# A change to a kernel

A Trainium2 kernel in raw Bass. Each change is traced through the code before it is run; then its result is given, and at the end why.

## The inputs

From the reference program:

~~~python
kernel_name = 'mk_seq_postln_d1_jaxref_r4_5f08f1'
~~~

The reference program's inputs, by name, type and shape:

~~~text
L0_attn_x: float32 [2, 2048, 256]
L0_attn_w_in: float32 [256, 1288]
L0_attn_conv_w: float32 [768, 4]
L0_attn_conv_b: float32 [768]
L0_attn_dt_bias: float32 [8]
L0_attn_a_log: float32 [8]
L0_attn_d_skip: float32 [8]
L0_attn_norm_w: float32 [512]
L0_attn_w_out: float32 [512, 256]
L0_attn_w_fc: float32 [256, 1024]
L0_attn_w_proj: float32 [1024, 256]
L0_ffn_w1_w: float32 [1024, 256]
L0_ffn_w1_s: float32 [1024]
L0_ffn_w2_w: float32 [1024, 256]
L0_ffn_w2_s: float32 [1024]
L0_ffn_h1_w: float32 [1024, 1024]
L0_ffn_h1_s: float32 [1024]
L0_ffn_h2_w: float32 [1024, 1024]
L0_ffn_h2_s: float32 [1024]
L0_ffn_w3_w: float32 [256, 1024]
L0_ffn_w3_s: float32 [256]
~~~

## The kernel

This version passes the check below. Parts that the changes do not touch are left out, as marked.

~~~python
from contextlib import ExitStack
import concourse.bass as bass
from concourse import mybir
F32 = mybir.dt.float32
F32R = mybir.dt.float32r
I32 = mybir.dt.int32
BF16 = mybir.dt.bfloat16
ALU = mybir.AluOpType
ACT = mybir.ActivationFunctionType
AX = mybir.AxisListType
P = 128
TILE = 512
CH = TILE // P
D = 256
KD = D // P
INNER = 512
KI = INNER // P
HEADS = 8
# ... lines 19 to 23 left out
PROJ = 2 * INNER + 2 * P + HEADS
HID = 4 * D
KH = HID // P
# ... lines 27 to 30 left out
FAR = 1e30
# ... lines 32 to 57 stand in the diff
TAIL = orders([f"fc{j}" for j in range(3, KH)], [])
ACT_BANKS, DVE_BANKS = 2, 3
# ... lines 60 to 62 left out
FFN_COLS = {"w1": (0, KD, HID), "w2": (KD * HID, KD, HID), "h1": (2 * KD * HID, KH, HID),
            "h2": ((2 * KD + KH) * HID, KH, HID), "w3": ((2 * KD + 2 * KH) * HID, KH, D)}
FFN_WORDS = (2 * KD + 2 * KH) * HID + KH * D
CHECKS = 4
class Where:
    def __init__(self, orders, i, before):
        self.orders = orders
        self.first = [sum(len(o[n]) for o in before) for n in range(3)]
        self.base = [f + len(o) * i for f, o in zip(self.first, orders)]
    def act(self, name):
        return self.base[0] + self.orders[0].index(name)
    def dve(self, name):
        return self.base[1] + self.orders[1].index(name)
# ... lines 76 to 79 left out
    def dve_bank(self, name):
        return ACT_BANKS + (self.first[1] + self.orders[1].index(name)) % DVE_BANKS
# ... lines 82 to 88 stand in the diff
    SEQ_TILES = seq_len // TILE
    PIECE = FFN_WORDS // TILES
    HALVES = 2
    PART = PIECE // HALVES
# ... lines 93 to 96 left out
    w_last = Where(LAST, 0, (HEAD, FIRST) + (LOOP,) * (TILES - 2))
    w_tail = Where(TAIL, 0, (HEAD, FIRST) + (LOOP,) * (TILES - 2) + (LAST,))
    ctx = ExitStack()
    with ctx:
        def sb(name, shape, dt=F32, into=ctx):
            return into.enter_context(nc.sbuf_tensor(name, shape, dt))
        def sem(name):
            return ctx.enter_context(nc.semaphore(name))
# ... lines 105 to 129 left out
        rows = lambda ap, at: (ap.rearrange("n f -> (n f)")[bass.ds(at, TILE * D)]
# ... lines 131 to 136 stand in the diff
        lowsum = sb("lowsum", [P, TILES * CHECKS])
        w_in_hi, w_in_lo = sb("w_in_hi", [P, KD, PROJ], F32R), sb("w_in_lo", [P, KD, PROJ], F32R)
        w1_sb, w2_sb = (w[:].rearrange("p k n -> p (k n)")[:, 0:KD * HID].rearrange("p (k n) -> p k n", k=KD)
                        for w in (w_in_hi, w_in_lo))
        x_in = sb("x_in", [P, CH, D])
        scale = sb("scale", [P, 4, KH])
        s_params = sem("params_loaded")
        s_masks = sem("masks_ready")
        s_stage = [sem(f"{n}_staged") for n in ("w_in", "w_out", "w_fc", "w_proj")]
        s_nw = sem("w_out_scaled")
        s_whi = sem("weight_hi_ready")
        s_wlo = sem("weight_lo_ready")
# ... lines 149 to 153 left out
        def load_ffn(sp, name, dst, s):
            at, k, n = FFN_COLS[name]
            sp.dma_start(dst[:].bitcast(F32), raw[:, at:at + k * n].rearrange("p (k n) -> p k n", k=k)).then_inc(s, 16)
        a_ctx = ctx.enter_context(ExitStack())
        A = lambda name, shape, dt=F32: sb(name, shape, dt, a_ctx)
# ... lines 159 to 165 stand in the diff
        w_fc_hi, w_fc_lo = A("w_fc_hi", [P, KD, HID], F32R), A("w_fc_lo", [P, KD, HID], F32R)
        w_pj_hi, w_pj_lo = A("w_pj_hi", [P, KH, D], F32R), A("w_pj_lo", [P, KH, D], F32R)
        conv_w_sb, conv_b_sb = A("conv_w_sb", [P, MC, TAPS]), A("conv_b_sb", [P, MC])
        dt_bias_b, neg_a, dskip_b = A("dt_bias_b", [P, HEADS]), A("neg_a", [P, HEADS]), A("dskip_b", [P, HEADS])
# ... lines 170 to 181 stand in the diff
        a = a4[:, 0, :]
        dec = A("dec", [P, 3, CH * HEADS])
        stat = A("stat", [P, 9, CH])
        ssx, lnx, rsx, ssy, lny, rsy, ssh, lnh, r2h = (stat[:, i, :] for i in range(9))
        bn, mv, rsv = A("bn", [P, CH, 6]), A("mv", [P, 3, CH]), A("rsv", [P, CH])
        cum_l, cum_s = A("cum_l", [P, P], F32R), A("cum_s", [P, P], F32R)
        to_l, from_s = A("to_l", [P, HEADS, P], F32R), A("from_s", [P, CH, P], F32R)
        E = A("E", [P, 2, HEADS, P])
        GB = A("GB", [P, 2, 2 * P])
        xt, u, ud, y = (A(n, [P, 2, INNER]) for n in ("xt", "u", "ud", "y"))
        S = A("S", [P, 2, INNER])
        tmp = A("tmp", [P, INNER])
        half = tmp[:, 0:P]
# ... lines 195 to 197 left out
        MB = 3
# ... lines 199 to 204 left out
        st_bank = banks[5]
        pj_banks = banks[6:8]
        staged = [(xp[:].rearrange("p m n -> p (m n)")[:, 0:KD * PROJ], w_in_hi, w_in_lo, w_in),
                  (x1[:].rearrange("p c n -> p (c n)"), w_out_hi, w_out_lo, w_out),
                  (E[:].rearrange("p b h n -> p (b h n)"), w_fc_hi, w_fc_lo, w_fc),
                  (chk_xh[:, 0:KH * D], w_pj_hi, w_pj_lo, w_proj)]
# ... lines 211 to 220 stand in the diff
        s_di = sem("dve_item_ready")
        s_dd = sem("dve_item_drained")
# ... lines 223 to 228 stand in the diff
        s_start = sem("halo_and_state_cleared")
        s_own = sem("own_masks_ready")
        s_chi = sem("sum_hi_ready")
        s_clo = sem("sum_lo_ready")
# ... lines 233 to 244 left out
        s_cum = sem("sums_to_chunk_middle_ready")
# ... lines 246 to 256 left out
        s_as = sem("act_step")
# ... lines 258 to 270 stand in the diff
                def load_half(n, at):
                    ge(sp, s_sum, 2 * n)
                    sp.dma_start(chk, w_ffn[:, bass.ds(at, PART)]).then_inc(s_chk, 16)
                def copy_piece(at):
                    sp.dma_start(raw[:, bass.ds(at, PIECE)], w_ffn[:, bass.ds(at, PIECE)]).then_inc(s_raw, 16)
                def store_x1(t, at):
                    sp.wait_ge(s_x1, CH * t + CH)
# ... lines 278 to 283 stand in the diff
                    if s is s_stage[0]:
                        for dst, src in ((a_log_b, a_log.partition_broadcast(P)),
                                         (dt_bias_b, dt_bias.partition_broadcast(P)),
# ... lines 287 to 302 stand in the diff
                        store_x1(i - 2, at_out)
                    if at_x is not None:
                        load_x(i + 2, at_x)
# ... lines 306 to 328 stand in the diff
            @block.tensor
            def _(pe):
                def three(o, hi, lo, rhi, rlo, first, last):
                    pe.matmul(o, lo, rhi, start=first, stop=False, skip_group_check=True)
                    pe.matmul(o, hi, rlo, start=False, stop=False, skip_group_check=True)
                    return pe.matmul(o, hi, rhi, start=False, stop=last, skip_group_check=True)
                def act_item(w, name):
                    pe.wait_ge(s_ad, w.act(name) + 1)
                    return banks[w.act_bank(name)]
                def dve_item(w, name):
                    pe.wait_ge(s_dd, w.dve(name) + 1)
# ... lines 340 to 352 stand in the diff
                    for k in range(KD):
# ... lines 354 to 372 stand in the diff
                    tok = slice(c * P, (c + 1) * P)
# ... lines 374 to 385 stand in the diff
                    b = act_item(w, f"xt{c}")
                    pe.wait_ge(s_xc, MC * i + MC - 1)
                    for m in range(KI):
                        last = pe.transpose(b[:, m * P:(m + 1) * P], xc[:, m, tok], ident[:])
                    last.then_inc(s_ai, 1)
                def turn_b(w, i, c):
                    tok = slice(c * P, (c + 1) * P)
                    b = act_item(w, f"gb{c}")
                    pe.wait_ge(s_xc, MC * i + MC)
                    pe.transpose(b[:, P:2 * P], xc[:, KI, tok], ident[:])
                    pe.matmul(b[:, 0:P], xc[:, KI, tok], xc[:, KI + 1, tok], start=True, stop=True,
# ... lines 397 to 415 stand in the diff
                    pe.wait_ge(s_sup, CH * i + c + 1)
                    pe.matmul(b[:], xc[:, KI + 1, tok], S[:, c % 2, :], start=True, stop=True).then_inc(s_di, 1)
# ... lines 418 to 420 left out
                    for n in range(HEADS):
# ... lines 422 to 427 stand in the diff
                    pe.wait_ge(s_y, CH * i + c + 1)
                    for k in range(KI):
                        last = pe.transpose(b[:, k * P:(k + 1) * P], y[:, c % 2, k * P:(k + 1) * P], ident[:])
                    last.then_inc(s_di, 1)
                def out_rows(w, i, c):
                    b = dve_item(w, f"wo{c}")
                    dve_drained(w, f"yT{c}")
                    for k in range(KI):
                        last = three(b[:, 0:D], yT_hi[:, k, :], yT_lo[:, k, :],
                                     w_out_hi[:, k, :], w_out_lo[:, k, :], k == 0, k == KI - 1)
                    last.then_inc(s_di, 1)
# ... lines 439 to 454 left out
                def proj(i, j):
# ... lines 456 to 458 left out
                    for c in range(CH):
                        tok = slice(c * P, (c + 1) * P)
                        o = pj_banks[c // 2][:, (c % 2) * D:(c % 2 + 1) * D]
                        last = three(o, m_hi[:, j % MB, tok], m_lo[:, j % MB, tok], w_pj_hi[:, j, :],
                                     w_pj_lo[:, j, :], j == 0 and c % 2 == 0, j == KH - 1)
                    last.then_inc(s_pj, 1)
                def iteration(w, i, mlp, more):
                    turn_x(w, i, 0)
# ... lines 467 to 473 stand in the diff
                    main(w, i, 0)
                    if mlp:
# ... lines 476 to 489 left out
                    if mlp:
# ... lines 491 to 504 stand in the diff
                        fc(w, 7)
                    turn_x(w, i, 3)
# ... lines 507 to 519 stand in the diff
                    main(w, i, 3)
# ... lines 521 to 528 left out
                    if more:
                        z_rows(w, 0)
# ... lines 531 to 537 stand in the diff
                        z_rows(w, 3)
                    fc(w, 0, w)
                    fc(w, 1)
# ... lines 541 to 556 stand in the diff
                with pe.Fori(2, TILES - 1) as i:
# ... lines 558 to 566 left out
            def _(act):
# ... lines 568 to 571 left out
                def item(w, name):
                    act.wait_ge(s_ai, w.act(name) + 1)
                    return banks[w.act_bank(name)]
                def hi_part(w, name, dst):
                    act.wait_ge(s_di, w.dve(name) + 1)
                    nc.scalar.activation(dst, banks[w.dve_bank(name)][:], ACT.Copy).then_inc(s_hi, 1)
                def x_rms(step, t):
                    act.wait_ge(s_x, 16 * t + 16)
                    for c in range(CH):
# ... lines 581 to 590 stand in the diff
                        ge(act, s_halo, t)
# ... lines 592 to 600 stand in the diff
                    step.link(nc.scalar.activation(e_dt, ab_dt, ACT.Exp, scale=-1.0))
# ... lines 602 to 612 left out
                def rows(w, i, c):
                    b = item(w, f"xt{c}")
                    if c >= 2:
                        act.wait_ge(s_u, 3 * (CH * i + c - 1))
                    nc.scalar.activation(xt[:, c % 2, :], b[:], ACT.Copy).then_inc(s_ad, 1)
                def scores(w, i, c):
                    b = item(w, f"gb{c}")
                    if c >= 2:
                        act.wait_ge(s_si, CH * i + c - 1)
# ... lines 622 to 633 stand in the diff
                    for dst, r in ((cum_l, slice(0, P // 2)), (cum_s, slice(P // 2, P))):
                        nc.scalar.activation(dst[r, :], st_bank[r, 0:P], ACT.Copy).then_inc(s_chi, 1)
# ... lines 636 to 674 left out
                def iteration(w, i, before, more):
                    mlp = before is not None
# ... lines 677 to 679 left out
                    if mlp:
# ... lines 681 to 689 stand in the diff
                    if more:
# ... lines 691 to 708 left out
                        fc_square(w, i - 1, 5)
# ... lines 710 to 722 stand in the diff
                    rows(w, i, 3)
# ... lines 724 to 769 left out
                act.preload_act_table_set(LOG_EXP)
# ... lines 771 to 783 stand in the diff
# ... lines 784 to 808 left out
            def _(pool):
                pool.memset(ident[:], 0.0).then_inc(s_masks, 1)
                pool.memset(ones[:], 1.0).then_inc(s_masks, 1)
# ... lines 812 to 818 stand in the diff
                pool.affine_select(out=tri_le[:], in_=ones[:], compare_op=ALU.is_ge, fill=0.0, base=0,
                                   pattern=[[1, P]], channel_multiplier=-1).then_inc(s_masks, 1)
                pool.affine_select(out=tri_gt[:], in_=ones[:], compare_op=ALU.is_gt, fill=0.0, base=0,
                                   pattern=[[-1, P]], channel_multiplier=1).then_inc(s_masks, 1)
# ... lines 823 to 830 stand in the diff
                    st, hi, lo, _ = staged[n]
                    pool.wait_ge(s_wlo, n)
# ... lines 833 to 836 left out
                def decay_operands(w, t):
                    pool.wait_ge(s_clo, 2 * t + 2)
                    if w is None:
# ... lines 840 to 846 stand in the diff
                    nc.gpsimd.tensor_tensor(
                        from_s[:], cum_s[:].bitcast(F32).unsqueeze(1).broadcast_to([P, CH, P]),
                        own_chunk[:].unsqueeze(2).broadcast_to([P, CH, P]), ALU.mult).then_inc(s_dop, 1)
# ... lines 850 to 857 left out
                def rows(w, i, c):
                    b = c % 2
                    hs = slice(c * HEADS, (c + 1) * HEADS)
                    pool.wait_ge(s_ad, w.act(f"xt{c}") + 1 + ACT_BANKS)
                    if c >= 2:
                        pool.wait_ge(s_si, CH * i + c - 1)
                    nc.gpsimd.tensor_tensor(heads(u[:, b, :]), heads(xt[:, b, :]), bc(dt[:, hs]),
# ... lines 865 to 871 stand in the diff
                        pool.wait_ge(s_rsy, CH * i + c - 1)
                        pool.wait_ge(s_di, w.dve(f"yT{c - 2}") + 1)
                    nc.gpsimd.tensor_tensor(heads(y[:, b, :]), heads(xt[:, b, :]), bc(dskip_b[:]),
                                            ALU.mult).then_inc(s_u, 1)
# ... lines 876 to 881 stand in the diff
                    rows(w, i, 0)
# ... lines 883 to 911 left out
            def _(dve):
# ... lines 913 to 920 left out
                def item(w, name):
                    dve.wait_ge(s_di, w.dve(name) + 1)
                    return banks[w.dve_bank(name)]
                def lo_part(w, name, hi, lo):
                    dve.wait_ge(s_hi, w.hi(name) + 1)
# ... lines 926 to 938 stand in the diff
                        for m in ms:
                            if tap == 0:
                                dve.wait_ge(s_ad, w.act(f"xbc{m}") + 1 + ACT_BANKS)
# ... lines 942 to 946 left out
                            if tap == TAPS - 2:
# ... lines 948 to 957 stand in the diff
                    step.link(nc.vector.tensor_tensor(r_dt, e_dt, c_dt, ALU.subtract))
# ... lines 959 to 965 left out
                def sums_lo(t):
                    dve.wait_ge(s_chi, 2 * t + 2)
                    for n, dst in enumerate((cum_l, cum_s)):
                        r = slice(n * 64 + 32, n * 64 + 64)
                        nc.vector.tensor_tensor(dst[r, :], st_bank[r, 0:P], dst[r, :].bitcast(F32),
                                                ALU.subtract).then_inc(s_clo, 1)
                def halo(t):
                    dve.wait_ge(s_cv, MC * t + MC)
# ... lines 974 to 981 stand in the diff
# ... lines 982 to 1044 left out
                def scale_x1(t):
                    dve.wait_ge(s_rsv, t + 1)
                    for c in range(CH):
                        nc.vector.tensor_scalar(x1[:, c, :], x1[:, c, :], mv[:, 0, c:c + 1], rsv[:, c:c + 1],
                                                ALU.subtract, ALU.mult).then_inc(s_x1, 1)
                def iteration(w, i, before, more, norm):
# ... lines 1051 to 1059 stand in the diff
                        m_lo_part(i - 1, 3)
# ... lines 1061 to 1063 left out
                    if more:
# ... lines 1065 to 1086 stand in the diff
                        taps(step, w, i + 1, (4, 0))
# ... lines 1088 to 1117 left out
                nc.vector.tensor_reduce(own_chunk[:], ident[:].rearrange("p (r c h) -> p c r h", c=CH, h=HEADS),
                                        AX.XY, ALU.add).then_inc(s_own, 1)
# ... lines 1120 to 1129 stand in the diff
                    part = staged[1][0][:, k * D:(k + 1) * D]
                    nc.vector.tensor_scalar(part, part, norm_w_sb[:, k:k + 1], None, ALU.mult).then_inc(s_nw, 1)
                dve.wait_ge(s_wlo, 1)
                nc.vector.memset(xp[:, :, 0:HALO], 0.0).then_inc(s_start, 1)
# ... lines 1134 to 1140 stand in the diff
                dt_and_a(step, 0)
# ... lines 1142 to 1227 left out
                def act_item(i, n):
                    pe.wait_ge(s_gd, NBA * i + n + 1)
                    return g_bank(n)
                def dve_item(i, n):
                    pe.wait_ge(s_td, NBD * i + KD + n + 1)
                    return t_bank(KD + n)
# ... lines 1234 to 1263 left out
                    def out_rows(j):
                        pe.wait_ge(s_split, 3 * KH * i + 2 * KH + j + 1)
                        if j == 0:
                            pe.wait_ge(s_accd, 2 * i + 1)
                        for c in range(CH):
                            tok = slice(c * P, (c + 1) * P)
                            last = two(acc[c // 2][:, (c % 2) * D:(c % 2 + 1) * D], w3_sb[:, j, :], hA_hi[:, j, tok],
                                       hA_lo[:, j, tok], j == 0 and c % 2 == 0, j == KH - 1, rows_out=True)
                        last.then_inc(s_acc, 1)
# ... lines 1273 to 1311 left out
                def tile(i, more):
                    def item(n):
                        act.wait_ge(s_gi, NBA * i + n + 1)
                        return g_bank(n)
                    def gate_hi(j):
                        act.wait_ge(s_td, NBD * i + KD + j + 1 + B_DVE_BANKS)
                        nc.scalar.activation(hA_hi[:, j, :], full[:, j % FULL, :], ACT.Copy).then_inc(s_ghi, 1)
                    for j in range(KH):
                        b = item(j)
                        nc.scalar.activation(gate[:, j % 2, :], b[:], ACT.Silu, scale=scale[:, 0, j:j + 1]).then_inc(s_gd, 1)
                        if j > 0:
                            gate_hi(j - 1)
                    gate_hi(KH - 1)
                    for n in range(KH, 3 * KH):
                        b = item(n)
                        act.wait_ge(s_split, 3 * KH * i + n - FULL + 1)
                        nc.scalar.activation(full[:, n % FULL, :], b[:], ACT.Gelu,
                                             scale=scale[:, 1 + n // KH, n % KH:n % KH + 1]).then_inc(s_gd, 1)
                        if more and n == 2 * KH + TURN - 1:
                            turned(i + 1)
# ... lines 1332 to 1416 left out
def kernel(**inputs):
# ... lines 1418 to 1424 left out
    batch, seq, width = x.shape
# ... lines 1426 to 1431 stand in the diff
        "dt_bias": get(f + "dt_bias"),
# ... lines 1433 to 1453 left out
~~~

## The check

Each version is built for the chip and then run in the instruction-level simulator with its race detector on. The run must end, and the outputs must be finite and agree with the reference within bounds. A version can fail by a data race, a semaphore race, a deadlock, NaN or inf, wrong values, a read of memory that it has not written, or a refusal by the build. The simulator fills memory that was never written with NaN and refuses most reads of bytes that still belong to an earlier tile.

## Change 1, to the kernel above

~~~diff
--- before.py
+++ after.py
@@ -32,26 +32,26 @@
 CONV_ORDER = (4, 0, 1, 2, 3, 5)
 TURN_XN = CH - 2
 def pre_items(c):
-    return [f"{n}{c}" for n in ("xt", "gb", "dlo", "dhi")]
+    return [f"{n}{c}" for n in ("xt", "gb")]
 def act_items(mlp, more):
     fcs = lambda *js: [f"fc{j}" for j in js]
-    order = ["xt0", "gb0", "cums", "dlo0", "dhi0"]
+    order = ["xt0", "gb0"]
     order += fcs(3) * mlp + pre_items(1) + fcs(4) * mlp
-    order += fcs(5) * mlp + pre_items(2) + fcs(6) * mlp + ["dt"] * more
-    order += fcs(7) * mlp + ["xt3", "gb3"] + ["xbc4", "xbc0"] * more + ["dlo3", "dhi3"]
+    order += fcs(5) * mlp + pre_items(2) + fcs(6) * mlp
+    order += fcs(7) * mlp + ["xt3", "gb3"] + ["xbc4", "xbc0"] * more
     order += ["xbc1", "xbc2", "xbc3", "xbc5", "z0", "z1", "z2", "z3"] * more
     return order + fcs(0, 1, 2)
 def dve_items(more):
-    order = ["yoff0", "ydiag0"]
-    order += ["yT0", "yoff1", "ydiag1"] + ["xnT0", "xnT1"] * more + ["wo0"]
-    order += ["yT1", "yoff2", "ydiag2", "wo1"] + ["dtv"] * more
+    order = ["dlo0", "dhi0", "yoff0", "ydiag0", "dlo1", "dhi1"]
+    order += ["yT0", "yoff1", "ydiag1", "dlo2", "dhi2", "wo0"]
+    order += ["yT1", "yoff2", "ydiag2", "dlo3", "dhi3", "wo1"] + ["dtv"] * more
     order += ["yT2", "yoff3", "ydiag3", "wo2"]
     return order + ["yT3", "wo3", "hT0", "hT1"]
 def hi_items(order):
     return [n for n in order if "T" in n]
 def orders(act, dve):
     return act, dve, hi_items(dve)
-HEAD = orders(["dt"] + [f"xbc{m}" for m in CONV_ORDER] + [f"z{c}" for c in range(CH)], ["xnT0", "xnT1", "dtv"])
+HEAD = orders([f"xbc{m}" for m in CONV_ORDER] + [f"z{c}" for c in range(CH)], ["dtv"])
 FIRST = orders(act_items(False, True), dve_items(True))
 LOOP = orders(act_items(True, True), dve_items(True))
 LAST = orders(act_items(True, False), dve_items(False))
@@ -82,7 +82,7 @@
 def ge(eng, s, value):
     if not (isinstance(value, int) and value <= 0):
         eng.wait_ge(s, value)
-def post_ln_block(nc, x, w_in, conv_w, conv_b, dt_bias, a_log, d_skip, norm_w, w_out, w_fc, w_proj,
+def post_ln_block(nc, x, x_t, w_in, conv_w, conv_b, dt_bias, a_log, d_skip, norm_w, w_out, w_fc, w_proj,
                   w_ffn, s1, s2, sh1, sh2, s3, out, seq_len):
     N = x.shape[0]
     TILES = N // TILE
@@ -131,6 +131,7 @@
                                .rearrange("(c p f) -> p c f", p=P, f=D))
         banks = [ctx.enter_context(nc.psum_tensor(f"bank{i}", [P, 512], F32)) for i in range(8)]
         raw = nc.dram_tensor("ffn_raw", (P, FFN_WORDS), F32, kind="Internal").ap()
+        rs_dram = nc.dram_tensor("x_rstd_row", (1, TILE), F32, kind="Internal").ap()
         x1_dram = nc.dram_tensor("x1_rows", (N, D), F32, kind="Internal").ap()
         ident, ones = sb("ident", [P, P]), sb("ones", [P, P])
         eps = sb("eps", [P, 4])
@@ -159,7 +160,7 @@
         tri_le = A("tri_le", [P, P])
         tri_gt = A("tri_gt", [P, P])
         tri_mid = A("tri_mid", [P, P])
-        ident_b, never = A("ident_b", [P, P], BF16), A("never", [P, P], BF16)
+        never = A("never", [P, P])
         own_head, own_chunk = A("own_head", [P, HEADS]), A("own_chunk", [P, CH])
         keep = A("keep", [P, TILES], I32)
         w_out_hi, w_out_lo = A("w_out_hi", [P, KI, D], F32R), A("w_out_lo", [P, KI, D], F32R)
@@ -170,12 +171,13 @@
         norm_w_sb, a_log_b = A("norm_w_sb", [P, KI]), A("a_log_b", [P, HEADS])
         x_res = A("x_res", [P, CH, D])
         junk = A("junk", [P, INNER])
-        xn = A("xn", [P, CH, D])
+        xT = A("xT", [P, KD, TILE])
+        x_rstd = A("x_rstd", [P, TILE])
         xnT_hi, xnT_lo = A("xnT_hi", [P, KD, TILE], F32R), A("xnT_lo", [P, KD, TILE], F32R)
         xp = A("xp", [P, MC, HALO + TILE])
         xc = A("xc", [P, MC, TILE])
         z_s = A("z_s", [P, CH, INNER])
-        dtT = A("dtT", [P, TILE])
+        w_dt = A("w_dt", [P, KD, 2 * HEADS], F32R)
         sm = A("sm", [P, 8, CH * HEADS])
         v_dt, ab_dt, e_dt, ln_dt, c_dt, r_dt, l_dt, dt = (sm[:, i, :] for i in range(8))
         a4 = A("a4", [P, 4, CH * HEADS])
@@ -211,10 +213,16 @@
         flat3 = lambda ap: ap[:].rearrange("p k n -> p (k n)")
         s_x = sem("x_loaded")
         s_xres = sem("x_kept")
+        s_xT = sem("xT_loaded")
         s_rsx = sem("x_rstd_ready")
+        s_rsd = sem("x_rstd_stored")
+        s_rsl = sem("x_rstd_spread")
         s_xn = sem("xn_ready")
+        s_xnh = sem("xn_hi_ready")
+        s_xnl = sem("xn_lo_ready")
         s_xh = sem("x_plus_h_ready")
         s_hst = sem("h_rms_step")
+        s_E = sem("decays_ready")
         s_EG = sem("decayed_scores_ready")
         s_ai = sem("act_item_ready")
         s_ad = sem("act_item_drained")
@@ -223,6 +231,10 @@
         s_hi = sem("activation_hi_ready")
         s_dtl = sem("dt_log_ready")
         s_a = sem("a_ready")
+        s_dec = sem("chunk_decays_ready")
+        s_tot = sem("chunk_totals_ready")
+        s_vdt = sem("dt_bias_step")
+        s_wdt = sem("dt_weights_ready")
         s_cv = sem("conv_ready")
         s_xc = sem("xc_ready")
         s_halo = sem("halo_kept")
@@ -258,13 +270,23 @@
         s_ds = sem("dve_step")
         def m_split(eng, t, j):
             eng.wait_ge((s_ml, s_mld)[j % 2], KH // 2 * t + j // 2 + 1)
-        MASKS = 16
+        MASKS = 14
         with nc.Block() as block:
             @block.sync
             def _(sp):
                 def load_x(t, at):
-                    ge(sp, s_xn, CH * t)
+                    ge(sp, s_rsx, t)
                     sp.dma_start(x_in[:], rows(x, at)).then_inc(s_x, 16)
+                def load_xT(t, at):
+                    ge(sp, s_xnl, t)
+                    sp.dma_start(xT[:], x_t[:, bass.ds(at, TILE)].rearrange("(k p) n -> p k n", p=P)).then_inc(s_xT, 16)
+                def spread_rstd(t):
+                    row = rs_dram[0, :]
+                    sp.wait_ge(s_rsx, t + 1)
+                    sp.dma_start(row.rearrange("(c p) -> p c", p=P), rsx).then_inc(s_rsd, 16)
+                    sp.wait_ge(s_rsd, 16 * t + 16)
+                    ge(sp, s_xn, t)
+                    sp.dma_start(x_rstd[:], row.partition_broadcast(P)).then_inc(s_rsl, 16)
                 def load_residual(t, at):
                     ge(sp, s_xh, t)
                     sp.dma_start(x_res[:], rows(x, at)).then_inc(s_xres, 16)
@@ -278,6 +300,7 @@
                     sp.dma_start(rows(x1_dram, at), x1[:]).then_inc(s_x1o, 16)
                 sp.sem_inc(s_x1o, 1)
                 load_x(0, 0)
+                load_xT(0, 0)
                 for (dst, hi, lo, src), s in zip(staged, s_stage):
                     sp.dma_start(dst.rearrange("p (k n) -> p k n", n=src.shape[1]),
                                  src.rearrange("(k p) n -> p k n", p=P)).then_inc(s, 16)
@@ -287,16 +310,22 @@
                                          (dskip_b, d_skip.partition_broadcast(P)),
                                          (norm_w_sb, norm_w), (conv_w_sb, conv_w), (conv_b_sb, conv_b)):
                             sp.dma_start(dst[:], src).then_inc(s_params, 16)
+                spread_rstd(0)
                 load_residual(0, 0)
                 load_x(1, TILE * D)
+                load_xT(1, TILE)
+                spread_rstd(1)
                 sp.wait_ge(s_wlo, len(staged))
                 load_half(0, 0)
                 copy_piece(0)
                 load_half(1, PART)
                 load_x(2, 2 * TILE * D)
                 load_half(2, 2 * PART)
-                def tile(i, at, at_x, at_out, piece, half, next_half):
+                def tile(i, at, at_x, at_xT, at_out, piece, half, next_half):
                     load_residual(i, at)
+                    if at_xT is not None:
+                        load_xT(i + 1, at_xT)
+                        spread_rstd(i + 1)
                     copy_piece(piece)
                     load_half(2 * i + 1, half)
                     if at_out is not None:
@@ -306,23 +335,24 @@
                     if next_half is not None:
                         load_half(2 * i + 2, next_half)
                 ROWS = TILE * D
-                tile(1, ROWS, 3 * ROWS, None, PIECE, PIECE + PART, 2 * PIECE)
+                tile(1, ROWS, 3 * ROWS, 2 * TILE, None, PIECE, PIECE + PART, 2 * PIECE)
                 with sp.Fori(2, TILES - 2) as i:
                     at, at_x, at_out = (sp.snap((i + n) * ROWS) for n in (0, 2, -2))
+                    at_xT = sp.snap((i + 1) * TILE)
                     piece, half, next_half = (sp.snap(i * PIECE + n * PART) for n in range(3))
-                    tile(i, at, at_x, at_out, piece, half, next_half)
+                    tile(i, at, at_x, at_xT, at_out, piece, half, next_half)
                 i = TILES - 2
-                tile(i, i * ROWS, None, (i - 2) * ROWS, i * PIECE, i * PIECE + PART, (i + 1) * PIECE)
+                tile(i, i * ROWS, None, (i + 1) * TILE, (i - 2) * ROWS, i * PIECE, i * PIECE + PART, (i + 1) * PIECE)
                 i = TILES - 1
-                tile(i, i * ROWS, None, (i - 2) * ROWS, i * PIECE, i * PIECE + PART, None)
+                tile(i, i * ROWS, None, None, (i - 2) * ROWS, i * PIECE, i * PIECE + PART, None)
                 store_x1(TILES - 2, (TILES - 2) * ROWS)
                 for n, v in enumerate((s1, s2, sh1, sh2)):
                     sp.dma_start(scale[:, n, :], v).then_inc(s_par, 16)
                 sp.wait_ge(s_raw, 16 * TILES)
-                sp.wait_ge(s_ai, w_last.act("cums") + 1)
+                sp.wait_ge(s_ai, w_last.act("xt0") + 1)
                 load_ffn(sp, "w1", w1_sb, s_w[0])
                 load_ffn(sp, "w2", w2_sb, s_w[1])
-                sp.wait_ge(s_xn, CH * TILES)
+                sp.wait_ge(s_rsx, TILES)
                 sp.wait_ge(s_x1o, 16 * (TILES - 1) + 1)
                 sp.dma_start(x_in[:], rows(x1_dram, 0)).then_inc(s_x1i, 16)
                 store_x1(TILES - 1, (TILES - 1) * TILE * D)
@@ -340,13 +370,6 @@
                     return banks[w.dve_bank(name)]
                 def dve_drained(w, name):
                     pe.wait_ge(s_dd, w.dve(name) + 1 + DVE_BANKS)
-                def turn_xn(w, t):
-                    pe.wait_ge(s_xn, CH * t + CH)
-                    for k in range(KD):
-                        b = dve_item(w, f"xnT{k}")
-                        for c in range(CH):
-                            last = pe.transpose(b[:, c * P:(c + 1) * P], xn[:, c, k * P:(k + 1) * P], ident[:])
-                        last.then_inc(s_di, 1)
                 def xbc(w, m):
                     b = act_item(w, f"xbc{m}")
                     cols = slice(INNER + m * P, INNER + (m + 1) * P)
@@ -354,19 +377,16 @@
                         last = three(b[:], w_in_hi[:, k, cols], w_in_lo[:, k, cols],
                                      xnT_hi[:, k, :], xnT_lo[:, k, :], k == 0, k == KD - 1)
                     last.then_inc(s_ai, 1)
-                def dt_rows(w):
-                    b = act_item(w, "dt")
-                    dve_drained(w, "xnT1")
-                    cols = slice(PROJ - HEADS, PROJ)
-                    for k in range(KD):
-                        last = three(b[0:HEADS, :], w_in_hi[:, k, cols], w_in_lo[:, k, cols],
-                                     xnT_hi[:, k, :], xnT_lo[:, k, :], k == 0, k == KD - 1)
-                    last.then_inc(s_ai, 1)
-                def turn_dt(w):
+                def dt_rows(w, t):
                     b = dve_item(w, "dtv")
-                    pe.wait_ge(s_ad, w.act("dt") + 1 + ACT_BANKS)
+                    pe.wait_ge(s_xnl, t + 1)
                     for c in range(CH):
-                        last = pe.transpose(b[:, c * P:(c + 1) * P], dtT[:, c * P:(c + 1) * P], ident[:])
+                        tok, o = slice(c * P, (c + 1) * P), b[:, c * 2 * HEADS:(c + 1) * 2 * HEADS]
+                        for k in range(KD):
+                            pe.matmul(o, xnT_hi[:, k, tok], w_dt[:, k, :], start=c == 0 and k == 0, stop=False,
+                                      skip_group_check=True)
+                            last = pe.matmul(o[:, 0:HEADS], xnT_lo[:, k, tok], w_dt[:, k, 0:HEADS], start=False,
+                                             stop=c == CH - 1 and k == KD - 1, skip_group_check=True)
                     last.then_inc(s_di, 1)
                 def z_rows(w, c):
                     b = act_item(w, f"z{c}")
@@ -374,12 +394,6 @@
                     for k in range(KD):
                         last = three(b[:], xnT_hi[:, k, tok], xnT_lo[:, k, tok],
                                      w_in_hi[:, k, 0:INNER], w_in_lo[:, k, 0:INNER], k == 0, k == KD - 1)
-                    last.then_inc(s_ai, 1)
-                def sums_of_a(w, i):
-                    b = act_item(w, "cums")
-                    pe.wait_ge(s_a, i + 1)
-                    for n, tri in enumerate((tri_le, tri_gt, ones)):
-                        last = pe.matmul(b[:, n * CH * HEADS:(n + 1) * CH * HEADS], tri[:], a, start=True, stop=True)
                     last.then_inc(s_ai, 1)
                 def turn_x(w, i, c):
                     tok = slice(c * P, (c + 1) * P)
@@ -397,19 +411,19 @@
                               skip_group_check=True).then_inc(s_ai, 1)
                 def exponents(w, i, c):
                     for n, name in enumerate(("dlo", "dhi")):
-                        b = act_item(w, f"{name}{c}")
+                        b = dve_item(w, f"{name}{c}")
                         if c == 0 and n == 0:
                             pe.wait_ge(s_dop, 2 * i + 2)
                         src = to_l[:, n * 4:n * 4 + 4, :].rearrange("p h l -> p (h l)")
-                        pe.matmul(b[:], from_s[:, c, :], src, start=True, stop=False)
-                        pe.matmul(b[:].rearrange("p (h l) -> p h l", l=P), ident_b[:],
-                                  never[:].unsqueeze(1).broadcast_to([P, 4, P]), start=False,
-                                  stop=True).then_inc(s_ai, 1)
-                def sums_to_middle(t):
+                        pe.matmul(b[:], from_s[:, c, :], src, start=True, stop=True).then_inc(s_di, 1)
+                def sums(t):
                     pe.wait_ge(s_a, t + 1)
                     pe.wait_ge(s_sup, CH * t + 1)
-                    pe.matmul(st_bank[:, 0:P], a4[:].rearrange("p r n -> p (r n)"), tri_mid[:], start=True,
-                              stop=True).then_inc(s_cum, 1)
+                    pe.matmul(st_bank[:, 0:P], a4[:].rearrange("p r n -> p (r n)"), tri_mid[:], start=True, stop=True)
+                    for n, tri in enumerate((tri_le, tri_gt)):
+                        last = pe.matmul(st_bank[:, P + n * CH * HEADS:P + (n + 1) * CH * HEADS], tri[:], a, start=True,
+                                         stop=True)
+                    last.then_inc(s_cum, 1)
                 def main(w, i, c):
                     tok = slice(c * P, (c + 1) * P)
                     b = dve_item(w, f"yoff{c}")
@@ -422,6 +436,8 @@
                         hs = slice(n * HDIM, (n + 1) * HDIM)
                         last = pe.matmul(b[:, hs], E[:, c % 2, n, :], u[:, c % 2, hs], start=True, stop=True)
                     last.then_inc(s_di, 1)
+                    if c == 0:
+                        pe.wait_ge(s_dec, i + 1)
                     pe.matmul(st_bank[:], GB[:, c % 2, P:2 * P], ud[:, c % 2, :], start=True, stop=True).then_inc(s_si, 1)
                 def turn_y(w, i, c):
                     b = dve_item(w, f"yT{c}")
@@ -467,7 +483,6 @@
                     if mlp:
                         proj(i - 1, 0)
                     turn_b(w, i, 0)
-                    sums_of_a(w, i)
                     exponents(w, i, 0)
                     if mlp:
                         proj(i - 1, 1)
@@ -491,14 +506,10 @@
                         proj(i - 1, 4)
                     turn_b(w, i, 2)
                     exponents(w, i, 2)
-                    if more:
-                        turn_xn(w, i + 1)
                     out_rows(w, i, 0)
                     if mlp:
                         fc(w, 6)
                         proj(i - 1, 5)
-                    if more:
-                        dt_rows(w)
                     turn_y(w, i, 1)
                     main(w, i, 2)
                     if mlp:
@@ -507,13 +518,12 @@
                     if mlp:
                         proj(i - 1, 6)
                     turn_b(w, i, 3)
-                    if more:
+                    exponents(w, i, 3)
+                    out_rows(w, i, 1)
+                    if more:
+                        dt_rows(w, i + 1)
                         xbc(w, 4)
                         xbc(w, 0)
-                    exponents(w, i, 3)
-                    out_rows(w, i, 1)
-                    if more:
-                        turn_dt(w)
                     if mlp:
                         proj(i - 1, 7)
                     turn_y(w, i, 2)
@@ -531,7 +541,7 @@
                         z_rows(w, 1)
                     out_rows(w, i, 3)
                     if more:
-                        sums_to_middle(i + 1)
+                        sums(i + 1)
                         z_rows(w, 2)
                     turn_h(w)
                     if more:
@@ -541,16 +551,14 @@
                     fc(w, 2)
                 pe.wait_ge(s_masks, MASKS)
                 w = w_head
-                turn_xn(w, 0)
+                pe.wait_ge(s_wdt, 2)
+                dt_rows(w, 0)
                 pe.wait_ge(s_wlo, 1)
-                dt_rows(w)
                 for m in CONV_ORDER:
                     xbc(w, m)
-                    if m == CONV_ORDER[0]:
-                        turn_dt(w)
                 for c in range(CH):
                     z_rows(w, c)
-                sums_to_middle(0)
+                sums(0)
                 pe.wait_ge(s_wlo, len(staged))
                 iteration(w_first, 0, False, True)
                 iteration(w_loop(1), 1, True, True)
@@ -581,10 +589,11 @@
                         step.link(nc.scalar.activation(junk[:, 0:D], x_in[:, c, :], ACT.Square,
                                                        accum_out=ssx[:, c:c + 1]))
                     step.link(nc.scalar.activation(lnx, ssx, ACT.Ln, scale=1.0 / D, bias=eps[:, 0:1]))
+                    ge(act, s_rsd, 16 * t)
                     nc.scalar.activation(rsx, lnx, ACT.Exp, scale=-0.5).then_inc(s_rsx, 1)
-                def xnT(w):
-                    for k in range(KD):
-                        hi_part(w, f"xnT{k}", xnT_hi[:, k, :])
+                def xn_hi(t):
+                    act.wait_ge(s_xn, t + 1)
+                    nc.scalar.activation(flat3(xnT_hi), flat3(xT), ACT.Copy).then_inc(s_xnh, 1)
                 def xbc(w, t, m):
                     b = item(w, f"xbc{m}")
                     if m == CONV_ORDER[0]:
@@ -592,9 +601,6 @@
                     nc.scalar.activation(xp[:, m, HALO:], b[:], ACT.Copy)
                     nc.scalar.activation(xc[:, m, :], b[:], ACT.Copy,
                                          scale=conv_w_sb[:, m, TAPS - 1:TAPS]).then_inc(s_ad, 1)
-                def dt_copy(w):
-                    b = item(w, "dt")
-                    nc.scalar.activation(dtT[0:HEADS, :], b[0:HEADS, :], ACT.Copy).then_inc(s_ad, 1)
                 def softplus(step, w):
                     act.wait_ge(s_dd, w.dve("dtv") + 1 + DVE_BANKS)
                     step.link(nc.scalar.activation(ab_dt, v_dt, ACT.Abs))
@@ -622,12 +628,9 @@
                         act.wait_ge(s_EG, CH * i + c - 1)
                     nc.scalar.activation(GB[:, c % 2, :], b[:, 0:2 * P], ACT.Copy).then_inc(s_ad, 1)
                 def decays(w, i, c):
-                    for half, name in enumerate(("dlo", "dhi")):
-                        b = item(w, f"{name}{c}")
-                        if c >= 2:
-                            act.wait_ge(s_di, w.dve(f"ydiag{c - 2}") + 1)
-                        dst = E[:, c % 2, half * 4:half * 4 + 4, :].rearrange("p h l -> p (h l)")
-                        nc.scalar.activation(dst, b[:], ACT.Exp).then_inc(s_ad, 1)
+                    act.wait_ge(s_dd, w.dve(f"dhi{c}") + 1 + DVE_BANKS)
+                    e = E[:, c % 2, :, :].rearrange("p h l -> p (h l)")
+                    nc.scalar.activation(e, e, ACT.Exp).then_inc(s_E, 1)
                 def sums_hi(t):
                     act.wait_ge(s_cum, t + 1)
                     ge(act, s_dop, 2 * t)
@@ -681,9 +684,9 @@
                         fc_square(before, i - 1, 2)
                     scores(w, i, 0)
                     act.preload_act_table_set(LOG_EXP)
-                    b = item(w, "cums")
-                    nc.scalar.activation(dec[:].rearrange("p n c -> p (n c)"), b[:, 0:3 * CH * HEADS],
-                                         ACT.Exp).then_inc(s_ad, 1)
+                    act.wait_ge(s_clo, 2 * i + 2)
+                    nc.scalar.activation(dec[:, 0:2, :].rearrange("p n c -> p (n c)"),
+                                         st_bank[:, P:P + 2 * CH * HEADS], ACT.Exp).then_inc(s_dec, 1)
                     decays(w, i, 0)
                     if mlp:
                         h_rms(i - 1, before)
@@ -710,13 +713,11 @@
                     scores(w, i, 2)
                     decays(w, i, 2)
                     if more:
-                        xnT(w)
+                        xn_hi(i + 1)
                     gate_rms(step, w, i, 0)
                     if mlp:
                         fc(w, i - 1, 6)
                         fc_square(w, i - 1, 6)
-                    if more:
-                        dt_copy(w)
                     yT(w, 1)
                     if mlp:
                         fc(w, i - 1, 7)
@@ -771,13 +772,13 @@
                 act.wait_ge(s_masks, MASKS)
                 x_rms(step, 0)
                 act.wait_ge(s_stage[0], 16)
+                staged_dt = staged[0][0].rearrange("p (k n) -> p k n", k=KD)[:, :, PROJ - HEADS:]
+                nc.scalar.activation(w_dt[:, :, 0:HEADS], staged_dt, ACT.Copy).then_inc(s_wdt, 1)
                 nc.scalar.activation(flat3(w_in_hi), staged[0][0], ACT.Copy).then_inc(s_whi, 1)
                 w = w_head
-                xnT(w)
+                xn_hi(0)
                 act.wait_ge(s_params, 96)
                 nc.scalar.activation(neg_a[:], a_log_b[:], ACT.Exp).then_inc(s_nega, 1)
-                act.wait_ge(s_wlo, 1)
-                dt_copy(w)
                 for j, m in enumerate(CONV_ORDER):
                     xbc(w, 0, m)
                     if j == 3:
@@ -812,7 +813,6 @@
                 for n, v in enumerate((EPS_OUT, EPS_GATE, 1.0, -0.5)):
                     pool.memset(eps[:, n:n + 1], v).then_inc(s_masks, 1)
                 pool.memset(S[:, 0, :], 0.0).then_inc(s_masks, 1)
-                pool.memset(dtT[:], 0.0).then_inc(s_masks, 1)
                 pool.wait_ge(s_masks, 2)
                 pool.affine_select(out=ident[:], in_=ident[:], compare_op=ALU.not_equal, fill=1.0, base=0,
                                    pattern=[[-1, P]], channel_multiplier=1).then_inc(s_masks, 1)
@@ -823,8 +823,7 @@
                 pool.affine_select(out=half, in_=ones[:], compare_op=ALU.is_ge, fill=0.0, base=P // 2 - 1,
                                    pattern=[[0, P]], channel_multiplier=-1).then_inc(s_masks, 1)
                 pool.memset(rsv[:], 0.0).then_inc(s_masks, 1)
-                pool.wait_ge(s_masks, MASKS - 3)
-                nc.gpsimd.tensor_copy(ident_b[:], ident[:]).then_inc(s_masks, 1)
+                pool.wait_ge(s_masks, MASKS - 2)
                 nc.gpsimd.tensor_scalar(never[:], tri_le[:], -1.0, FAR, ALU.add, ALU.mult).then_inc(s_masks, 1)
                 nc.gpsimd.tensor_tensor(tri_mid[:], tri_le[:], half, ALU.subtract).then_inc(s_masks, 1)
                 for n in range(1, len(staged)):
@@ -840,7 +839,7 @@
                         pool.wait_ge(s_own, 4)
                         pool.wait_ge(s_wlo, len(staged))
                     else:
-                        pool.wait_ge(s_ai, w.act(f"dhi{CH - 1}") + 1)
+                        pool.wait_ge(s_di, w.dve(f"dhi{CH - 1}") + 1)
                     nc.gpsimd.tensor_tensor(
                         to_l[:], cum_l[:].bitcast(F32).unsqueeze(1).broadcast_to([P, HEADS, P]),
                         own_head[:].unsqueeze(2).broadcast_to([P, HEADS, P]), ALU.mult).then_inc(s_dop, 1)
@@ -865,7 +864,8 @@
                                             ALU.mult).then_inc(s_u, 1)
                     pool.wait_ge(s_u, 3 * (CH * i + c) + 1)
                     if c == 0:
-                        pool.wait_ge(s_ad, w.act("cums") + 1 + ACT_BANKS)
+                        pool.wait_ge(s_dec, i + 1)
+                        nc.gpsimd.tensor_tensor(dec[:, 2, :], dec[:, 0, :], dec[:, 1, :], ALU.mult).then_inc(s_tot, 1)
                     nc.gpsimd.tensor_tensor(heads(ud[:, b, :]), heads(u[:, b, :]), bc(dec[:, 1, hs]),
                                             ALU.mult).then_inc(s_u, 1)
                     if c >= 2:
@@ -876,6 +876,8 @@
                 def decay_state(i, c):
                     b, o = c % 2, 1 - c % 2
                     pool.wait_ge(s_sup, CH * i + c + 1)
+                    if c == 0:
+                        pool.wait_ge(s_tot, i + 1)
                     nc.gpsimd.tensor_tensor(heads(S[:, o, :]), heads(S[:, b, :]),
                                             bc(dec[:, 2, c * HEADS:(c + 1) * HEADS]), ALU.mult).then_inc(s_sdec, 1)
                 def iteration(w, i, mlp, more, norm):
@@ -926,13 +928,14 @@
                     nc.vector.tensor_tensor(lo, banks[w.dve_bank(name)][:], hi.bitcast(F32),
                                             ALU.subtract).then_inc(s_dd, 1)
                 def norm_x(t):
-                    dve.wait_ge(s_rsx, t + 1)
-                    for c in range(CH):
-                        nc.vector.tensor_scalar(xn[:, c, :], x_in[:, c, :], rsx[:, c:c + 1], None,
-                                                ALU.mult).then_inc(s_xn, 1)
-                def xnT(w):
-                    for k in range(KD):
-                        lo_part(w, f"xnT{k}", xnT_hi[:, k, :], xnT_lo[:, k, :])
+                    dve.wait_ge(s_xT, 16 * t + 16)
+                    dve.wait_ge(s_rsl, 16 * t + 16)
+                    nc.vector.tensor_tensor(xT[:], xT[:], x_rstd[:].unsqueeze(1).broadcast_to([P, KD, TILE]),
+                                            ALU.mult).then_inc(s_xn, 1)
+                def xn_lo(t):
+                    dve.wait_ge(s_xnh, t + 1)
+                    nc.vector.tensor_tensor(flat3(xnT_lo), flat3(xT), flat3(xnT_hi).bitcast(F32),
+                                            ALU.subtract).then_inc(s_xnl, 1)
                 def taps(step, w, t, ms):
                     marks = {}
                     for tap in range(TAPS - 1):
@@ -948,10 +951,12 @@
                                 ins.then_inc(s_cv, 1)
                             else:
                                 marks[m] = step.mark(ins)
-                def bias_dt(w):
-                    b = item(w, "dtv")
-                    nc.vector.tensor_tensor(chunks(v_dt), b[:].rearrange("p (c n) -> p c n", c=CH)[:, :, 0:HEADS],
-                                            per_chunk(dt_bias_b[:]), ALU.add).then_inc(s_dd, 1)
+                def bias_dt(w, t):
+                    b = item(w, "dtv")[:, 0:CH * 2 * HEADS].rearrange("p (c n) -> p c n", c=CH)
+                    nc.vector.tensor_tensor(chunks(v_dt), b[:, :, HEADS:], per_chunk(dt_bias_b[:]),
+                                            ALU.add).then_inc(s_vdt, 1)
+                    dve.wait_ge(s_vdt, t + 1)
+                    nc.vector.tensor_tensor(chunks(v_dt), b[:, :, 0:HEADS], chunks(v_dt), ALU.add).then_inc(s_dd, 1)
                 def dt_and_a(step, t):
                     dve.wait_ge(s_dtl, t + 1)
                     step.link(nc.vector.tensor_scalar(c_dt, e_dt, 1.0, -1.0, ALU.add, ALU.add))
@@ -974,8 +979,13 @@
                     k = keep[:, bass.ds(t, 1)].unsqueeze(2).broadcast_to([P, MC, HALO])
                     nc.vector.tensor_tensor(xp[:, :, 0:HALO].bitcast(I32), xp[:, :, TILE:].bitcast(I32), k,
                                             ALU.bitwise_and).then_inc(s_halo, 1)
+                def mask_exponents(w, c):
+                    for n, name in enumerate(("dlo", "dhi")):
+                        b = item(w, f"{name}{c}")
+                        nc.vector.tensor_tensor(E[:, c % 2, n * 4:n * 4 + 4, :], b[:].rearrange("p (h l) -> p h l", l=P),
+                                                never[:].unsqueeze(1).broadcast_to([P, 4, P]), ALU.min).then_inc(s_dd, 1)
                 def scores(w, i, c):
-                    dve.wait_ge(s_ad, w.act(f"dhi{c}") + 1 + ACT_BANKS)
+                    dve.wait_ge(s_E, CH * i + c + 1)
                     e = E[:, c % 2, :, :]
                     nc.vector.tensor_tensor(e, e, GB[:, c % 2, 0:P].unsqueeze(1).broadcast_to([P, HEADS, P]),
                                             ALU.mult).then_inc(s_EG, 1)
@@ -1051,9 +1061,11 @@
                     mlp = before is not None
                     per = F_STEPS + CM_STEPS
                     step = Steps(dve, s_ds, F_STEPS + per * i)
+                    mask_exponents(w, 0)
                     low_bits(i, 0)
                     scores(w, i, 0)
                     main(step, w, i, 0)
+                    mask_exponents(w, 1)
                     low_bits(i, 1)
                     if mlp:
                         x_plus_h(i - 1, before)
@@ -1065,22 +1077,24 @@
                         norm_x(i + 1)
                     yT(w, 0)
                     main(step, w, i, 1)
+                    mask_exponents(w, 2)
                     if mlp:
                         m_lo_part(i - 1, 5)
                     scores(w, i, 2)
                     if more:
-                        xnT(w)
+                        xn_lo(i + 1)
                     add_out(w, i, 0)
                     if norm:
                         scale_x1(i - 2)
                     yT(w, 1)
                     main(step, w, i, 2)
+                    mask_exponents(w, 3)
                     if mlp:
                         m_lo_part(i - 1, 7)
                     scores(w, i, 3)
                     add_out(w, i, 1)
                     if more:
-                        bias_dt(w)
+                        bias_dt(w, i + 1)
                     low_bits(i, 2)
                     low_bits(i, 3)
                     if more:
@@ -1120,10 +1134,14 @@
                 nc.vector.memset(cum_l[P // 2:P, :].bitcast(F32), -1.0).then_inc(s_own, 1)
                 nc.vector.memset(cum_s[0:P // 2, :].bitcast(F32), 1.0).then_inc(s_own, 1)
                 w = w_head
+                dve.wait_ge(s_wdt, 1)
+                staged_dt = staged[0][0].rearrange("p (k n) -> p k n", k=KD)[:, :, PROJ - HEADS:]
+                nc.vector.tensor_tensor(w_dt[:, :, HEADS:], staged_dt, w_dt[:, :, 0:HEADS].bitcast(F32),
+                                        ALU.subtract).then_inc(s_wdt, 1)
                 dve.wait_ge(s_whi, 1)
                 nc.vector.tensor_tensor(flat3(w_in_lo), staged[0][0], flat3(w_in_hi).bitcast(F32),
                                         ALU.subtract).then_inc(s_wlo, 1)
-                xnT(w)
+                xn_lo(0)
                 dve.wait_ge(s_stage[1], 16)
                 dve.wait_ge(s_params, 96)
                 for k in range(KI):
@@ -1134,7 +1152,7 @@
                 dve.wait_ge(s_nega, 1)
                 nc.vector.tensor_scalar(neg_a[:], neg_a[:], -1.0, None, ALU.mult).then_inc(s_nega, 1)
                 dve.wait_ge(s_start, 2 + TILES // SEQ_TILES)
-                bias_dt(w)
+                bias_dt(w, 0)
                 taps(step, w, 0, (4, 0))
                 taps(step, w, 0, (1, 2))
                 dve.wait_ge(s_nega, 2)
@@ -1426,6 +1444,7 @@
     f, g = "L0_attn_", "L0_ffn_"
     arrays = {
         "x": x.reshape(-1, width),
+        "x_t": x.reshape(-1, width).T,
         "w_in": get(f + "w_in"),
         "conv_w": np.ascontiguousarray(get(f + "conv_w").reshape(-1, P, TAPS).transpose(1, 0, 2)),
         "conv_b": channels(get(f + "conv_b")),
~~~

### Trace

1. The hunks in order, without judgement.
 - Item lists: `cums`, `dt`, `xnT*` go; `dlo/dhi` move from ACT to DVE banks; HEAD's DVE list becomes `["dtv"]`.
 - New arguments and DRAM: `x_t`, `rs_dram`.
 - SBUF: `ident_b`, `xn`, `dtT` go; `never` becomes F32; `xT`, `x_rstd`, `w_dt` come.
 - New semaphores: s_xT, s_rsd, s_rsl, s_xnh, s_xnl, s_E, s_dec, s_tot, s_vdt, s_wdt. MASKS 16 becomes 14.
 - SP: `load_xT`, `spread_rstd`, changed waits for `load_x`, w1 and x_in.
 - PE: `dt_rows` now yields token rows, `exponents` uses DVE banks, `sums` writes st_bank columns 128..191.
 - ACT: `xn_hi`, `decays` in place on E, the dec Exp from st_bank, `w_dt` hi part.
 - Pool: dec[:,2] is a product; the to_l wait moves to s_di.
 - DVE: `norm_x` on xT, `xn_lo`, two-step `bias_dt`, `mask_exponents`, `w_dt` lo part.
 - Host: `x_t` follows `x`, as in the signature.

2. Bank rotation. DVE FIRST/LOOP lists: dlo0 dhi0 yoff0 ydiag0 dlo1 dhi1 (6), yT0 yoff1 ydiag1 dlo2 dhi2 wo0 (12), yT1 yoff2 ydiag2 dlo3 dhi3 wo1 dtv (19), yT2 yoff3 ydiag3 wo2 (23), yT3 wo3 hT0 hT1 (27). 27 % 3 = 0, so the loop's static bank is right on each trip. ACT's LOOP has 21 + 5 = 26 items, even for 2 banks. HEAD has 10 ACT items and 1 DVE item; `first` absorbs those.

3. Does each engine meet DVE items in that order? PE: exponents0, main0, then exponents2, out_rows0, turn_y1, main2, exponents3, out_rows1, dt_rows, turn_y2, main3. DVE: mask0, main0, mask1, yT0, main1, mask2, add_out0, yT1, main2, mask3, add_out1, bias_dt. They agree. PE's exponents1 and turn_y0 stand in left-out lines; chunks 2 and 3 have the same pattern. Bank waits: dlo1 (4) needs dhi0 (1) drained, dhi1 needs yoff0, yT0 needs ydiag0. DVE drains those without needing the later item.

4. MASKS: before `never`, the increments are ident 1, ones 1, eps 4, S 1, ident select 1, tri_le 1, tri_gt 1, half 1, rsv 1 = 12 = MASKS-2. Two more give 14. DVE reads `never` only after s_di from PE, which waited for 14.

5. The mask's value. `(tri_le - 1) * 1e30` is 0 or -1e30; `min` keeps a nonpositive allowed exponent and gives -1e30 elsewhere, so Exp gives 0. Sums of negative `a` are nonpositive, so clipping at 0 loses only rounding. One PSUM input and one SBUF input are legal on VectorE.

6. May mask_exponents overwrite E while ydiag still reads it? mask2 follows DVE's main1, which follows main0, which waited for ydiag0. mask0 of the next trip follows ydiag2 of the last. First use: PE waits `s_wlo, len(staged)` before exponents0, so E's staging of w_fc is over. Then Exp waits s_dd for dhi, scores waits `s_E, CH*i+c+1`: RAW is ordered both ways.

7. st_bank. Three start=True matmuls write disjoint columns; the Trainium skill's PSUM page says start clears bits, not data, and each group is one matmul. s_cum comes on the last, and matmuls complete in order. ACT sums_hi, then DVE sums_lo, then ACT's Exp after `s_clo, 2*i+2`: ACT and DVE do not meet in the bank. PE's state matmul at c=0 waits `s_dec, i+1`. dec rows: pool multiplies le by gt after s_dec; exp(le)·exp(gt) is the total's decay. Old readers of dec: main3's chain through s_sup precedes sums, so the new Exp follows them. decay_state waits s_tot.

8. `dt_rows`. Start only at c=0,k=0 clears the whole bank on all quadrants. For c=1,k=0 the 16 columns have clear bits and are overwritten; lo·hi adds to 0:8; k=1 adds. Columns 8:16 hold hi·lo. bias_dt sums 8:16 plus bias, waits `s_vdt, t+1`, then adds 0:8. All three products are there. w_dt: ACT writes 0:8 (s_wdt 1), DVE writes 8:16 (2), PE waits 2. Staged xp is overwritten by ACT only after PE has waited `s_wlo, 1`, which DVE increments later than its w_dt read.

9. xnT. xn_hi(i+1) overwrites what z_rows of the last trip read; ACT had waited for the z3 item. xn_lo follows through s_xnh. `dt_rows` waits `s_xnl, t+1` ahead of every xbc and z, replacing the removed `dve_drained(w, "xnT1")`.

10. rs_dram: the store of tile t is issued before `ge(sp, s_xn, t)`. Can it overwrite the row while broadcast t-1 reads it? DMAs on one queue are not ordered, per the Trainium skill's DMA page. For t=1, `load_xT(1)` stands before `spread_rstd(1)` and waits s_xnl 1; xn_lo(0) follows norm_x(0), which waited s_rsl 16. In tile(i), load_xT(i+1) waits s_xnl i+1, hence s_rsl 16(i+1). Closed for first, middle and last trips. rsx itself: `ge(act, s_rsd, 16 * t)` precedes its overwrite. x_in: s_rsx comes after the linked Squares.

11. Can SP hang at spread_rstd(1), which now stands before load_half(0)? It needs s_rsx 2 from x_rms(1). DVE in trip 0 runs mask0 before low_bits(0,0), which needs that half. ACT's decays(0) needs only mask0, and the `if more:` right after it is where the left-out lines can place x_rms. The call itself is not printed; nothing printed makes a cycle. Later trips: load_half(2i) is issued in tile(i-1); x_plus_h(i-1) precedes norm_x(i+1), so SP's order load_residual, load_xT, spread is met. load_half(2i+1) precedes low_bits(i,2).

12. Tail: w1 replaces w_in after xt0 of LAST, later in PE order than z3. x_in is free at s_rsx TILES. Space: -4096-2048-256-256+4096+2048+512+128 = +128 bytes. Strided DRAM in the rstd store costs a descriptor per element but is not an addressing fault; 512 descriptors are far below 65,535.

13. No fault was found. The riskiest new access is the rs_dram store against the previous broadcast, closed by `ge(sp, s_xnl, t)` in load_xT. What remains is the unprinted place of x_rms and builder rules on the strided store. The forecast is a pass.

Verdict before the run: it passes the check (chance of passing: 79 in 100).

### Result

The version was refused by the build.

~~~text
ValueError: Your last dimension for x_rstd_row ap.ap=[[1, 128], [128, 4]] isn't contiguous! This results in O(n) DMAs for 1 element each. Fix or silence with `dma_start(..., allow_slow_non_contiguous=True)` or `with nc.allow_non_contiguous_dma(reason=...)`, which add [1, 1] padding
  line 1470, in kernel: post_ln_block(nc, *args, out, seq)
  line 275, in post_ln_block: @block.sync
  line 313, in _: spread_rstd(0)
  line 286, in spread_rstd: sp.dma_start(row.rearrange("(c p) -> p c", p=P), rsx).then_inc(s_rsd, 16)
~~~

## Trying a fix

The message refuses the store in `spread_rstd(0)`. Its AP `[[1, 128], [128, 4]]` belongs to `x_rstd_row`: `row.rearrange("(c p) -> p c", p=P)` steps 1 over 128 partitions and 128 over the 4 chunks, so each last-dim element is separate. The change set this off by adding that store. Step 12 noted the strided descriptors but cleared them. A repair must make the last dimension contiguous and still give token `c * 128 + p` its own value. Storing as `(p c)` gives steps 4 and 1. Reordering in either DMA would keep one-element runs, so the permutation belongs in `norm_x`, where VectorE can step by 4 through `x_rstd`. One instruction per `k` keeps two free dimensions; `s_xn` then counts `KD` per tile, and both of its printed waits follow.

~~~diff
--- before.py
+++ after.py
@@ -284,7 +284,7 @@
                     row = rs_dram[0, :]
                     sp.wait_ge(s_rsx, t + 1)
-                    sp.dma_start(row.rearrange("(c p) -> p c", p=P), rsx).then_inc(s_rsd, 16)
+                    sp.dma_start(row.rearrange("(p c) -> p c", c=CH), rsx).then_inc(s_rsd, 16)
                     sp.wait_ge(s_rsd, 16 * t + 16)
-                    ge(sp, s_xn, t)
+                    ge(sp, s_xn, KD * t)
                     sp.dma_start(x_rstd[:], row.partition_broadcast(P)).then_inc(s_rsl, 16)
                 def load_residual(t, at):
@@ -593,5 +593,5 @@
                     nc.scalar.activation(rsx, lnx, ACT.Exp, scale=-0.5).then_inc(s_rsx, 1)
                 def xn_hi(t):
-                    act.wait_ge(s_xn, t + 1)
+                    act.wait_ge(s_xn, KD * t + KD)
                     nc.scalar.activation(flat3(xnT_hi), flat3(xT), ACT.Copy).then_inc(s_xnh, 1)
                 def xbc(w, t, m):
@@ -931,6 +931,8 @@
                     dve.wait_ge(s_xT, 16 * t + 16)
                     dve.wait_ge(s_rsl, 16 * t + 16)
-                    nc.vector.tensor_tensor(xT[:], xT[:], x_rstd[:].unsqueeze(1).broadcast_to([P, KD, TILE]),
-                                            ALU.mult).then_inc(s_xn, 1)
+                    for k in range(KD):
+                        part = xT[:, k, :].rearrange("p (c q) -> p c q", c=CH)
+                        nc.vector.tensor_tensor(part, part, x_rstd[:].rearrange("p (q c) -> p c q", c=CH),
+                                                ALU.mult).then_inc(s_xn, 1)
                 def xn_lo(t):
                     dve.wait_ge(s_xnh, t + 1)
~~~

The row now holds token `c * 128 + p` at `p * 4 + c`; store, broadcast and `norm_x` agree on that, and the last dimension of the store has step 1. Space is unchanged. `s_xn` rises by `KD` per tile, matched by the SP and ACT waits. The remaining risk is a second fault hidden by the early refusal: an order in left-out lines, such as the place of `x_rms`, or a race. A pass is more likely than not. Chance of passing: 69 in 100.

The patched version passed the check.

The run confirms that the build takes the contiguous store and that values and races pass with it; the patched version was not run on a chip. The patch cures the fault and gives up the single multiply, now `KD` instructions; that split was not tested alone. `norm_x` is not the one place, as "so the permutation belongs in `norm_x`" suggests: `load_x` could put token `4p + c` in `x_in[p, c]`, since `x_rms` needs only rows. Nor must a repair make the last dimension contiguous: the message also offers `allow_slow_non_contiguous=True`, which would keep the store and its one-element descriptors. This last was not run.

## Why change 1 failed

In a raw Bass kernel such as this one, the builder refuses a DMA pattern whose last dimension is strided, unless the call or a context around it allows it; the refusal and the two allowances come from the message itself. The Trainium skill's DMA page gives the ground: such a dimension lowers to one descriptor per element. Before the change `rsx` never left SBUF: `norm_x` took it as a per-partition scalar, so these values needed no DMA.

On a chip. The build refuses this version, so no program exists and nothing reaches a chip.

The trace in hindsight. Step 12 went wrong. It met the very access and closed it with "Strided DRAM in the rstd store costs a descriptor per element but is not an addressing fault; 512 descriptors are far below 65,535". Its count of 512 is right, but it tested only addressing and the descriptor limit of one engine, and took a costly pattern for an accepted one.

Step 13 then named "builder rules on the strided store" as a remainder, yet called the order of the `rs_dram` accesses the riskiest, which step 10 had already closed. Writing out the steps of `"(c p) -> p c"` would have shown a last dimension of step 128 and count 4, which this builder refuses with no allowance given.

Recounted, the 27 and 26 items of step 2, the 14 masks of step 4 and the +128 bytes of step 12 hold.

To carry over. When a change adds a DMA through a rearranged DRAM pattern, write out its [step, count] pairs: a last dimension with a step above 1 and a count above 1, and no explicit allowance, is refused by this builder in raw Bass. If the order is then changed to suit the rule, check that the producer and every reader of the data agree on the same order.
